# A change to a kernel

A Trainium2 kernel in raw Bass for eight cores. Each change is traced through the code before it is run; then its result is given, and at the end why.

## The inputs

The reference program's inputs, by name, type and shape, before any split over the cores:

~~~text
L0_attn_hidden_states: float32 [8, 2048, 1024]
L0_attn_Wq: float32 [256, 1024]
L0_attn_Wk: float32 [256, 1024]
L0_attn_Wv: float32 [1024, 1024]
L0_attn_Wo: float32 [1024, 1024]
L0_attn_g_weight: float32 [64]
L0_ffn_W1: float32 [4096, 1024]
L0_ffn_b1: float32 [4096]
L0_ffn_W2: float32 [1024, 4096]
L0_ffn_b2: float32 [1024]
~~~

## The kernel

This version passes the check below. Parts that the changes do not touch are left out, as marked.

~~~python
import contextlib
import math
import numpy as np
import concourse.bass as bass
import concourse.mybir as mybir
from concourse.bass_utils import run_bass_kernel_spmd
F32 = mybir.dt.float32
BF16 = mybir.dt.bfloat16
AF = mybir.ActivationFunctionType
ALU = mybir.AluOpType
AX = mybir.AxisListType.X
T = 2048
D = 1024
E = 64
FF = 4096
NT = 16
KD = 8
NI = 32
NJ = 32
SC = 1.0 / math.sqrt(32.0)
BI = 4.0 / math.sqrt(32.0)
KB = 1024
SBUF_BASE = 16512
EMPTIED_BY = {"q": "D", "k": "D", "qk": "D", "qg": "A", "qv": "AD", "s": "A",
              "vk": "AD", "v": "A", "kx": "A", "q2": "A", "vv": "A", "v1": "A", "t": "A",
              "wo": "D", "th": "D"}
TH_SLOT = 26
def ln_tile(i):
    return {0: 5, 1: 6, 2: 8, 3: 9}.get(i, i + 7 if i <= 8 else None)
LN_LATE = {0: 4, 2: 7, 4: 10}
def turned_first(i):
    t = ln_tile(i - 1) if i else None
    return () if t is None else (t,)
def turned_late(i):
    return (LN_LATE[i],) if i in LN_LATE else ()
def own_unit(n):
    if 16 <= n < 28:
        return ("kx", n)
    return ("v", n) if n % 16 == 15 else ("vk", n)
# ... lines 40 to 53 left out
def side_value(B):
    return {2: 18, 3: 22, 5: 26}[B]
def value_unit(n):
    if not 16 <= n < 28:
        return own_unit(n)
    m, r = divmod(n - 16, 4)
    return (("vv", n), ("vv", n - 1), ("qv", (2, 3, 5)[m]), ("v1", n))[r]
def square_unit(B):
    return ("qv" if B in (2, 3, 5) else "qg", B)
N_FIRST = 17
N_SETUP = 26
# ... lines 65 to 83 left out
UNITS = unit_table()
UID = {u: n for n, u in enumerate(UNITS)}
A_DONE = []
D_DONE = []
# ... lines 88 to 90 left out
PAIR_NO = [(n - UID[("s", 31)]) % 2 for n in range(len(UNITS))]
# ... lines 92 to 95 left out
LAST_ON_PAIR = [max([m for m in range(n) if PAIR_NO[m] == PAIR_NO[n]], default=None)
                for n in range(len(UNITS))]
LOADS = [("a1", n) for n in range(16)] + [("t1", n) for n in range(12)]
# ... lines 99 to 101 left out
LID = {x: n for n, x in enumerate(LOADS)}
STG = [n % 2 for n in range(28)] + [None] * (len(LOADS) - 28)
# ... lines 104 to 107 left out
ORD = [STG[:n + 1].count(STG[n]) for n in range(len(LOADS))]
GP_Q = {3: 1, 6: 2, 10: 3, 14: 4, 18: 5, 22: 6, 26: 7}
GP_LOADS = {8: [0, 1], 25: [16], 26: [17], 30: [18]}
# ... lines 111 to 114 left out
T_PE = 4
# ... lines 116 to 118 left out
def updates(i):
    return i + 1 if i < 15 else i
NU = 16
NG = 2 * NU
PRODUCTS = ("P1", "P7", "P5", "P6", "P2", "P4", "P3")
def up_order():
    order = []
    for g in range(NG):
        for name in PRODUCTS:
            if name not in ("P7", "P4"):
                order.append((g, name))
            elif g >= 2:
                order.append((g - 1, name))
        if g == 0:
            order += [(0, "P7"), (0, "P4")]
    return order + [(NG - 1, "P7"), (NG - 1, "P4")]
UP_NO = {x: n + 1 for n, x in enumerate(up_order())}
DOWN_NO = {}
for _q in (0, 1):
    for _b in ("C11", "C12", "C21", "C22"):
        DOWN_NO[(_q, _b)] = len(DOWN_NO) + 1
for _q in range(2, 8):
    for _b in ("P1", "P5", "P6", "P2", "P7", "P3", "P4"):
        DOWN_NO[(_q, _b)] = len(DOWN_NO) + 1
OUT = []
# ... lines 144 to 149 left out
COPIED = [n for n in range(32) if n // 4 not in (1, 7)]
COPY_NO = {n: k + 1 for k, n in enumerate(COPIED)}
def out_no(q, name):
    return 4 * q + [x[0] for x in OUT[4 * q:4 * q + 4]].index(name)
LAST_OF = {"C11": "P2", "C22": "P7", "C12": "P3", "C21": "P4"}
ROW_SUM_AT = {21: "T1", 23: "T2", 25: "T4", 27: "T3"}
SIGN_AT = {22: 0, 24: 1, 26: 2, 28: 3, 29: 4, 30: 5, 31: 6}
def build_program():
    nc = bass.Bass("TRN2", target_bir_lowering=False)
    x_d = nc.dram_tensor("x", [T, D], F32, kind="ExternalInput").ap()
    wqk_d = nc.dram_tensor("wqk", [2, 128, KD, 256], F32, kind="ExternalInput").ap()
    wv_d = nc.dram_tensor("wv", [2, KD, 128, 512], F32, kind="ExternalInput").ap()
    wo_d = nc.dram_tensor("wo", [KD, 2, 128, 512], F32, kind="ExternalInput").ap()
    g_d = nc.dram_tensor("g128", [128, 1], F32, kind="ExternalInput").ap()
    w1_d = nc.dram_tensor("w1r", [16, 4, 128, 512], F32, kind="ExternalInput").ap()
    b1_d = nc.dram_tensor("b1r", [128, 32], F32, kind="ExternalInput").ap()
    w2_d = nc.dram_tensor("w2r", [16, 4, 128, 512], F32, kind="ExternalInput").ap()
    b2_d = nc.dram_tensor("b2r", [1, D], F32, kind="ExternalInput").ap()
    out_d = nc.dram_tensor("out", [T, D], F32, kind="ExternalOutput").ap()
    h_scr = nc.dram_tensor("h_scr", [NJ, 128, 4, 256], BF16, kind="Internal").ap()
    def at(name, shape, dt, off_kb):
        return nc.alloc_sbuf_tensor_at(name, shape, dt,
                                       offset=SBUF_BASE + int(off_kb * KB))
# ... lines 173 to 178 left out
    tx = {("T1", 0): at("tx10", [128, 4, 4, 128], BF16, 60),
          ("T2", 0): at("tx20", [128, 4, 4, 128], BF16, 76),
          ("T4", 0): at("tx40", [128, 4, 4, 128], BF16, 200),
          ("T1", 1): at("tx11", [128, 4, 4, 128], BF16, 84),
          ("T2", 1): at("tx21", [128, 4, 4, 128], BF16, 88),
          ("T4", 1): at("tx41", [128, 4, 4, 128], BF16, 48)}
    hP = [at("hP0", [128, 4, 16, 2, 128], BF16, 148),
          at("hP1", [128, 4, 16, 2, 128], BF16, 116)]
    hst = at("hst", [128, 2, 1024], BF16, 80)
    s5 = at("s5", [128, 2, 512], F32, 180)
    u2 = at("u2", [128, 2, 512], F32, 184)
    stg2 = [at(f"sta{n}", [128, 2048], F32, kb) for n, kb in enumerate((100, 108, 188))]
    w2r_at = (188, 192, 196, 72, 100, 104, 108, 112, 76, 84, 88, 92, 96, 64, 68, 80)
    wr = [at(f"wr{u}", [128, 4, 512], BF16, kb) for u, kb in enumerate(w2r_at)]
    tw = {"T1": at("tw1", [128, 16, 512], BF16, 0),
          "T2": at("tw2", [128, 16, 512], BF16, 16),
          "T4": at("tw4", [128, 16, 512], BF16, 48)}
    hS = {"S1": at("hS1", [128, 16, 128], BF16, 200),
          "S2": at("hS2", [128, 16, 128], BF16, 184),
          "S4": at("hS4", [128, 16, 128], BF16, 32)}
    ds5 = at("ds5", [128, 512], F32, 180)
    du2 = at("du2", [128, 512], F32, 182)
    ob = at("ob", [128, 4, 512], F32, 36)
    ld = [at(f"ld{n}", [128, 512], F32, kb) for n, kb in enumerate((205.5, 44, 46))]
    rst = at("rst", [128, 3, D], F32, 64)
    wqk = at("wqk_sb", [128, 2, KD, 256], BF16, 76)
    wv = at("wv_sb", [128, 2, KD, 512], BF16, 84)
    xr = at("xr", [128, 4, D], F32, 60)
    xn_tm = at("xn_tm", [128, 2, D], BF16, 200)
    ident = at("ident", [128, 128], BF16, 196.25)
    hio = at("hio", [128, 8], F32, 48.25)
    htmp = at("htmp", [128, 8], F32, 48.5)
    hmask = at("hmask", [128, 8], F32, 48.75)
    wo = at("wo_sb", [128, KD, D], BF16, 100)
    yT = at("yT", [128, NT, KD, 128], BF16, 116)
    qblk = at("qblk", [128, 2, 8, 512], BF16, 148)
    qkT = at("qkT", [128, 2, 2, 512], BF16, 164)
    vk = at("vk", [128, 2, 1024], BF16, 168)
    v2 = at("v2", [128, 12, 512], BF16, 48)
    kf0 = at("kf0", [128, 2, 8, 8, 16], BF16, 172)
# ... lines 219 to 228 left out
    KX = at("KX", [128, 8, 64], BF16, 196.5)
# ... lines 230 to 236 left out
    C_G, C_EPS, C_BI, C_Z, C_O, C_J = 0, 1, 2, 3, 4, 12
# ... lines 238 to 240 left out
    C_ST = 80
    C_MV = 104
    C_SD = 108
    C_RC = 110
    C_SS = 112
    C_SR = 128
    C_RI = 144
    C_ONES = 256
    def cc(col, n=1):
        return consts[:, col:col + n]
    nc.const_aps.register(F32, 0.0, cc(C_Z))
    nc.const_aps.register(F32, 1.0, cc(C_O))
    pSS = nc.alloc_psum_tensor("pSS", [128, 1024], F32)
    pST = nc.alloc_psum_tensor("pST", [128, 1024], F32)
    pY = nc.alloc_psum_tensor("pY", [128, 1024], F32)
    pW = nc.alloc_psum_tensor("pW", [128, 1024], F32)
    def set_of(g):
        return (pSS, pST) if g == 0 or g % 2 else (pW, pY)
    def set_before(g):
        return {0: None, 1: 0, 2: None}.get(g, g - 2)
    def up_bank(g, name):
        v, w = set_of(g)
        return {"C11": v[:, 0:512], "C12": v[:, 512:1024],
                "C21": w[:, 0:512], "C22": w[:, 512:1024]}[name]
    def down_bank(q, name):
        v, w = (pSS, pST) if q % 2 else (pW, pY)
        return {"C11": v[:, 0:512], "C12": v[:, 512:1024],
                "C21": w[:, 0:512], "C22": w[:, 512:1024]}[name]
    def h_part(q, u, par, half):
        return hP[u // 8][:, q % 4, 2 * (u % 8) + par, half, :]
    def h_parts(q, jh, par, half):
        return hP[jh][:, q % 4, par:16:2, half, :]
    def bank(key, half=0):
        t = (pSS, pW, pY)[PAIR_NO[UID[key]]]
        return t[:, 512 * half:512 * half + 512]
    def banks(key):
        return (pSS, pW, pY)[PAIR_NO[UID[key]]][:]
    ctx = contextlib.ExitStack()
    def S(name):
        return ctx.enter_context(nc.semaphore(name))
    class Ring:
        def __init__(self, name, k):
            self.s = [S(f"{name}{n}") for n in range(k)]
        def inc(self, dma, i):
            dma.then_inc(self.s[i % len(self.s)], 16)
        def wait_done(self, e, i):
            e.wait_ge(*ring_done(self, i))
    dC = S("dC"); dB2 = S("dB2"); dX = Ring("dX", 4); dA2 = Ring("dA2", 3)
    dQK = [S("dQK0"), S("dQK1")]; dV0 = [S("dV0a"), S("dV0b")]; dV1 = [S("dV1a"), S("dV1b")]; dWO = S("dWO")
    dQS = S("dQS"); dQP = S("dQP"); dQR = S("dQR"); dLD = Ring("dLD", 3)
    dRS = Ring("dRS", 3); dO = Ring("dO", 4);
    dL = [S(f"dL{n}") for n in range(6)]
    sIO = S("sIO"); gMK = S("gMK"); sMS = S("sMS"); sSU = S("sSU")
    sLB = S("sLB"); sLA = S("sLA"); sLS = S("sLS"); sLR = S("sLR"); sXN = S("sXN")
    pWU = S("pWU"); pYD = S("pYD"); pU = S("pU")
    pYT = S("pYT"); pTH = S("pTH"); pT = S("pT"); pP = S("pP"); pD = S("pD"); pDU = S("pDU")
    aT = S("aT"); aYT = S("aYT"); aW = S("aW"); aYS = S("aYS"); aRS = S("aRS"); aS0 = S("aS0")
    sA1 = S("sA1"); sA1D = S("sA1D"); sA2 = [S("sA2a"), S("sA2d")]; sSG = S("sSG"); sRW = S("sRW"); aG = S("aG")
    aSD = S("aSD"); aS5 = S("aS5"); aU2 = S("aU2")
    aDS = S("aDS"); aE = S("aE"); aD5 = S("aD5"); aDU = S("aDU")
    dQM = S("dQM"); dW = S("dW"); dKF = S("dKF"); dRD = S("dRD"); dRC = S("dRC")
    dNM = S("dNM"); dS1 = S("dS1"); sTR = S("sTR"); sTH = S("sTH"); sTC = S("sTC")
    sT1 = S("sT1"); sT2 = S("sT2"); sTA = S("sTA")
    dRB = S("dRB");  dOE = S("dOE"); dRU = S("dRU")
    dC12 = S("dC12"); dC22 = S("dC22"); sTS = S("sTS")
    sWA = S("sWA"); sWS = S("sWS"); sTW = S("sTW"); sTWA = S("sTWA"); sHA = S("sHA")
    sH = {"S1": S("sH1"), "S2": S("sH2"), "S3": S("sH3"), "S4": S("sH4")}
    dHS = [S("dHS0"), S("dHS1")]; dHL = Ring("dHL", 16)
    class Waits:
        def __init__(self, e):
            self.e = e
            self.met = {}
        def unmet(self, pairs):
            return [(s, v) for s, v in pairs if self.met.get(s.name, 0) < v]
        def wait_ge(self, s, v):
            if self.unmet([(s, v)]):
                self.e.wait_ge(s, v)
                self.met[s.name] = v
        def ahead(self, *pairs):
            left = self.unmet(pairs)
            for s, v in left[:-1]:
                self.wait_ge(s, v)
            return left[-1] if left else None
        def on(self, ins, pair):
            if pair is not None and self.unmet([pair]):
                ins._wait_ge(*pair)
                self.met[pair[0].name] = pair[1]
            return ins
    def loaded(key):
        n = LID[key]
        return dL[STG[n]], 16 * ORD[n]
    def filled(key):
        return pWU, UID[key] + 1
    def emptied(key):
        pairs = []
        if "A" in EMPTIED_BY[key[0]]:
            pairs.append((aW, A_DONE[UID[key]]))
        if "D" in EMPTIED_BY[key[0]]:
            pairs.append((dW, D_DONE[UID[key]]))
        return pairs
    def left_by(key):
        m = LAST_ON_PAIR[UID[key]]
        return [] if m is None else emptied(UNITS[m])
    def turned_pair(t):
        return (aT, t + 1) if t < T_PE else emptied(("t", t))[0]
    def ring_done(ring, i):
        return ring.s[i % len(ring.s)], 16 * (i // len(ring.s) + 1)
    def made(g, name):
        return pP, UP_NO[(g, name)]
    def down_made(q, name):
        return pD, DOWN_NO[(q, name)]
    def unit_filled(e, key):
        e.wait_ge(*filled(key))
    def unit_emptied(e, key):
        for s, v in emptied(key):
            e.wait_ge(s, v)
    def q_ready(e, B):
        unit_emptied(e, ("qk" if B else "q", B))
    TURN = (pW, pSS, pST, pY)
    def product(e, g, name):
        e.wait_ge(pP, UP_NO[(g, name)])
    def down_product(e, q, name):
        e.wait_ge(pD, DOWN_NO[(q, name)])
    def evicted(e, q, name):
        e.wait_ge(dOE, out_no(q, name) + 1)
    def bank_left(e, q, name):
        n = out_no(q, name)
        if n in COPY_NO:
            e.wait_ge(aE, COPY_NO[n])
        else:
            e.wait_ge(dOE, n + 1)
    def turned(e, t):
        if t < T_PE:
            e.wait_ge(aT, t + 1)
        else:
            unit_emptied(e, ("t", t))
    Q_SHARE = 4
    def values(n):
        return v2[:, n - 16, :] if 16 <= n < 28 else vk[:, n % 2, 0:512]
    def q_block(e, B, heads, done):
        q_ready(e, B)
        for h in heads:
            e.dma_start(out=qblk[16 * h:16 * h + 16, B % 2, h, :],
                        in_=qkT[16 * h:16 * h + 16, B % 2, 0, :]).then_inc(done, 16)
    def sync_stream(e):
        def x_in(t):
            dX.inc(e.dma_start(out=xr[:, t % 4, :],
                               in_=x_d[t * 128:(t + 1) * 128, :]), t)
        def x_next(t):
            e.wait_ge(sXN, t + 1)
            if t == 0:
                e.wait_ge(dQK[0], 16)
            elif t <= 2:
                e.wait_ge(dV0[t - 1], 16)
            if t + 4 < NT:
                x_in(t + 4)
# ... lines 397 to 400 left out
        def q_raw(B):
            q_ready(e, B)
            for g in range(2):
                e.dma_start(out=qf1[64:128, B % 2, g, :],
                            in_=qkT[64 * g:64 * g + 64, B % 2, 0, :]).then_inc(dQR, 16)
        def res_out(c):
            unit_emptied(e, ("wo", 16 + c))
            dRS.inc(e.dma_start(out=out_d[c * 128:(c + 1) * 128, :],
                                in_=rst[:, c % 3, :]), c)
        for t in range(3):
# ... lines 411 to 415 left out
        for i in range(NI):
            if i and i in LN_LATE:
                x_next(LN_LATE[i])
            if ln_tile(i) is not None:
                x_next(ln_tile(i))
            if side_unit(i) is not None and side_unit(i)[0] == "qk":
                q_block(e, i // 4 + 1, range(8 - Q_SHARE), dQS)
                q_raw(i // 4 + 1)
# ... lines 424 to 427 left out
        def a2_in(n):
            if n >= 3:
                e.wait_ge(sA2[(n - 3) % 2], (n - 3) // 2 + 1)
            else:
                unit_filled(e, ("wo", 31))
            dA2.inc(e.dma_start(
                out=stg2[n % 3][:].rearrange("p (m f) -> p m f", m=4, f=512),
                in_=w2_d[n].rearrange("m p f -> p m f")), n)
        for n in range(16):
            a2_in(n)
        def row_in(n):
            name, t, dh = OUT[n]
            if n in (1, 2):
                e.wait_ge(sT2, 16)
            if n >= 3:
                e.wait_ge(dOE, n - 2)
            dLD.inc(e.dma_start(out=ld[n % 3][:],
                                in_=x_d[t * 128:(t + 1) * 128,
                                        dh * 512:(dh + 1) * 512]), n)
        unit_emptied(e, ("wo", 31))
        for n in range(32):
            row_in(n)
        for n in range(28, 32):
            dO.wait_done(e, n)
    def gp_stream(e):
        e.iota(tio[:].rearrange("p a b -> p (a b)"), [[1, 128]], base=0,
               channel_multiplier=-1,
               allow_small_or_imprecise_dtypes=True).then_inc(sIO, 1)
        e.iota(hio[:], [[-16, 8]], base=0, channel_multiplier=1,
               allow_small_or_imprecise_dtypes=True).then_inc(sIO, 1)
        e.iota(mio[:, 0, :], [[-8, 4]], base=0, channel_multiplier=1,
               allow_small_or_imprecise_dtypes=True).then_inc(sIO, 1)
        e.iota(mio[:, 1, :], [[-16, 4]], base=-64, channel_multiplier=1,
               allow_small_or_imprecise_dtypes=True).then_inc(sIO, 1)
        e.wait_ge(sSU, N_FIRST)
        e.memset(m1[:], 0.0).then_inc(sMS, 1)
        e.memset(kf1[:].rearrange("p a g t -> p (a g t)"), 1.0).then_inc(sMS, 1)
        e.memset(qf1[:].rearrange("p a g t -> p (a g t)"), 1.0).then_inc(sMS, 1)
        e.memset(qblk[:, 1, :, :].rearrange("p h t -> p (h t)").bitcast(F32),
                 0.0).then_inc(sMS, 1)
# ... lines 468 to 475 left out
        def wo_in(n):
            e.dma_start(
                out=wo[:, 2 * n:2 * n + 2, :].rearrange("p k (h f) -> p (k h) f",
                                                        h=2, f=512),
                in_=wo_d[2 * n:2 * n + 2].rearrange("k h p f -> p (k h) f")
            ).then_inc(dWO, 16)
        def load(n):
# ... lines 483 to 494 left out
            if kind == "t2" and u in (8, 9):
                product(e, NG - 1, "P4")
            src = w1_d[u] if kind in ("a1", "t1") else w2_d[u]
            e.dma_start(out=stg[STG[n]][:].rearrange("p (m f) -> p m f", m=4, f=512),
# ... lines 499 to 520 left out
        for par in range(2):
            e.wait_ge(dHS[par], 16 * NU)
        def h_back(q, part):
            down_product(e, q, "C22" if q < 2 else "P4")
            jh, j0 = part // 2, 8 * (part % 2)
            dHL.inc(e.dma_start(
                out=hP[jh][:, q, j0:j0 + 8, :, :].rearrange("p j h t -> p j (h t)"),
                in_=h_scr[16 * jh + j0:16 * jh + j0 + 8, :, q, :].rearrange(
                    "j p x -> p j x")), 4 * q + part)
        def final_out(n):
            name, t, dh = OUT[n]
            e.wait_ge(dOE, n + 1)
            dO.inc(e.dma_start(out=out_d[t * 128:(t + 1) * 128,
                                         dh * 512:(dh + 1) * 512],
                               in_=ob[:, n % 4, :], accum_op=ALU.add), n)
        for c in (13, 14, 15):
            dRS.wait_done(e, c)
        for n in range(32):
            final_out(n)
            if n in (7, 11, 15, 19):
                for part in range(4):
                    h_back(n // 4 - 1, part)
    def vec_stream(e):
        w = Waits(e)
        su = [0]
        def pub(ins):
            su[0] += 1
            ins.then_inc(sSU, 1)
        def fence():
            e.wait_ge(sSU, su[0])
        def ln_a(t):
            s6 = C_ST + 12 * (t % 2)
            w.on(e.bn_stats(cc(s6, 6), xr[:, t % 4, 0:512]),
                 ring_done(dX, t)).then_inc(sLB, 1)
            e.bn_stats(cc(s6 + 6, 6), xr[:, t % 4, 512:1024]).then_inc(sLB, 1)
            w.on(e.bn_aggr(cc(C_MV + 2 * (t % 2), 2), cc(s6, 12)),
                 (sLB, 2 * t + 2)).then_inc(sLA, 1)
        def ln_b(t):
            w.on(e.reciprocal(cc(C_RC + t % 2), cc(C_SD + t % 2)),
                 (sLS, t + 1)).then_inc(sLR, 1)
            free = []
            if t >= T_PE + 2:
                free = [filled(("t", t - 2))]
            elif t >= 2:
                free = [(pT, t - 1)]
            p = w.ahead(*free, (sLR, t + 1))
            w.on(e.tensor_scalar(xn_tm[:, t % 2, :], xr[:, t % 4, :],
                                 cc(C_MV + 2 * (t % 2)), cc(C_RC + t % 2),
                                 ALU.subtract, ALU.mult), p).then_inc(sXN, 1)
# ... lines 570 to 582 left out
        pub(e.scalar_tensor_tensor(hmask[:], hio[:], 15.0, htmp[:], ALU.is_le,
                                   ALU.mult))
        pub(e.tensor_reduce(Bh[:], Ix[:, :, 0:16], AX, ALU.add))
        pub(e.tensor_copy(L0[:, :, 0, :], Ix[:, :, 0:16]))
        ixw = Ix[:, :, 1:17]
# ... lines 588 to 629 left out
        def empty_first(kind, half):
            w.on(e.tensor_copy(qkT[:, 0, half, :], bank((kind, 0))),
                 filled((kind, 0))).then_inc(dW, 1)
        def empty_qk(B):
            w.on(e.tensor_copy(qkT[:, B % 2, :, :].rearrange("p a t -> p (a t)"),
                               banks(("qk", B))), filled(("qk", B))).then_inc(dW, 1)
        def empty_kx(n):
            key = own_unit(n)
            if key[0] == "vk":
                w.on(e.tensor_copy(vk[:, n % 2, 512:1024], bank(key, 1)),
                     filled(key)).then_inc(dW, 1)
        def empty_v(B):
            w.on(e.tensor_copy(values(side_value(B)), bank(("qv", B), 1)),
                 filled(("qv", B))).then_inc(dW, 1)
# ... lines 644 to 672 left out
        def rms_and_scale(i):
            b = i % 2
            ri = cc(C_RI + 8 * b, 8)
            w.on(e.reciprocal(ri, cc(C_SR + 8 * b, 8)), (aRS, i + 1)).then_inc(dRC, 1)
            turned_out = [(pYT, i - 1)] if i >= 2 else []
            p = w.ahead(*turned_out, (dRC, i + 1))
            w.on(e.tensor_tensor(
                ytm[:, b, :].rearrange("p (h f) -> p h f", h=8, f=E),
                pY[:, 512 * b:512 * b + 512].rearrange("p (h f) -> p h f", h=8, f=E),
                ri.unsqueeze(2).broadcast_to([128, 8, E]), ALU.mult), p).then_inc(dNM, 1)
        def square_sums(i):
            b = i % 2
            w.on(e.tensor_reduce(cc(C_SS + 8 * b, 8),
                                 ysq[:].rearrange("p (h f) -> p h f", h=8, f=E),
                                 AX, ALU.add), (aYS, i + 1)).then_inc(dRD, 1)
        def empty_wo(i):
            c = i - 16
            sent = [ring_done(dRS, c - 3)] if c >= 3 else [(dB2, 16)]
            p = w.ahead(*sent, filled(("wo", i)))
            w.on(e.tensor_tensor(rst[:, c % 3, :], banks(("wo", i)), b2bc[:],
                                 ALU.add), p).then_inc(dW, 1)
        def abs_sum(key, col):
            w.on(e.tensor_reduce(cc(col), stg[STG[LID[key]]][:], AX, ALU.add,
                                 apply_absolute_value=True), loaded(key)).then_inc(sA1D, 1)
        def sum_part(i):
            if i in A1_SLOT and A1_SLOT.index(i) in A1_DVE:
                n = A1_SLOT.index(i)
                abs_sum(("a1", n), C_A1 + n)
        def abs_sum2(n):
            w.on(e.tensor_reduce(cc(C_A2 + n), stg2[n % 3][:], AX, ALU.add,
                                 apply_absolute_value=True),
                 ring_done(dA2, n)).then_inc(sA2[1], 1)
        def threshold(src, n, col):
            e.tensor_scalar(cc(C_TH), src, 1.0 / (FF * D), 1e-8, ALU.mult,
                            ALU.max).then_inc(sTH, 1)
            e.wait_ge(sTH, n + 1)
            e.tensor_scalar(cc(col), cc(C_TH), 0.5, None, ALU.mult).then_inc(sTC, 1)
            e.tensor_scalar(cc(col + 1), cc(C_TH), -0.5, None,
                            ALU.mult).then_inc(sTC, 1)
            e.wait_ge(sTC, 2 * n + 2)
        tern = [0]
        def ternary(dst, key, col, done, part=slice(0, 2048)):
            src = stg[STG[LID[key]]][:, part]
            dst = dst[:, part]
            w.on(e.tensor_single_scalar(dst, src, cc(col + 1), ALU.is_lt),
                 loaded(key)).then_inc(sTA, 1)
            tern[0] += 1
            last = w.on(e.scalar_tensor_tensor(dst, src, cc(col), dst, ALU.is_gt,
                                               ALU.subtract), (sTA, tern[0]))
            if part.stop == 2048:
                last.then_inc(done, 1)
        def ternary1(u, part=slice(0, 2048)):
            if u == 1:
                unit_filled(w, own_unit(31))
            if u == 2:
                for c in (13, 14, 15):
                    dRS.wait_done(w, c)
            if u >= 3:
                product(w, 2 * (u - 3) + 1, "P4")
            ternary(w1c[u % 3][:, 0:4, :].rearrange("p m f -> p (m f)"),
                    ("t1", u), C_T1, sT1, part)
        def sums1(u):
            c = w1c[u % 3]
            w.on(e.tensor_tensor(c[:, 4, :], c[:, 2, :], c[:, 3, :], ALU.add),
                 (sT1, u + 1)).then_inc(sWA, 1)
            w.on(e.tensor_tensor(c[:, 5, :], c[:, 4, :], c[:, 0, :], ALU.subtract),
                 (sWA, 2 * u + 1)).then_inc(sWA, 1)
            e.tensor_tensor(c[:, 2, :], c[:, 0, :], c[:, 2, :], ALU.subtract)
            w.on(e.tensor_tensor(c[:, 6, :], c[:, 1, :], c[:, 5, :], ALU.subtract),
                 (sWA, 2 * u + 2)).then_inc(sWS, 1)
        def ternary2(u):
            p = w.ahead(loaded(("t2", u)), (sSG, u + 1))
            dst = wr[u][:].rearrange("p j f -> p (j f)")
            w.on(e.scalar_tensor_tensor(dst, stg[STG[LID[("t2", u)]]][:], cc(C_T2), dst,
                                        ALU.is_gt, ALU.min), p).then_inc(sT2, 1)
        def row_sum(name, p):
# ... lines 749 to 763 left out
            w.on(e.tensor_tensor(out, x, y, ALU.subtract),
                 (sTS, no) if no not in (0, 4) else None).then_inc(sTS, 1)
        def add12(g):
            p = w.ahead((aU2, g + 1), made(g, "P3"))
            b = up_bank(g, "C12")
            w.on(e.tensor_tensor(b, b, u2[:, g % 2, :], ALU.add), p).then_inc(dC12, 1)
        def add22(g):
            m = set_before(g)
            read = [(aG, 2 * m + 2)] if m is not None else []
            p = w.ahead(*read, (aS5, g + 1), made(g, "P7"))
            w.on(e.tensor_tensor(up_bank(g, "C22"), up_bank(g, "C21"), s5[:, g % 2, :],
                                 ALU.add), p).then_inc(dC22, 1)
        empty_first("q", 0)
        p, = emptied(("q", 0))
# ... lines 778 to 783 left out
        for i in range(NI):
            B = i // 4
# ... lines 786 to 828 left out
            if i == TH_SLOT - 1:
                e.wait_ge(sA1, len(A1_ACT))
                e.wait_ge(sA1D, len(A1_DVE))
                e.tensor_reduce(cc(C_S1), cc(C_A1, 16), AX, ALU.add).then_inc(sTR, 1)
            if i == TH_SLOT:
                unit_filled(w, ("th", 0))
# ... lines 835 to 851 left out
        for g in range(2, NG):
# ... lines 853 to 864 left out
            if g == 20:
                e.wait_ge(sA2[0], 8)
                e.wait_ge(sA2[1], 8)
                e.tensor_reduce(cc(C_S2), cc(C_A2, 16), AX, ALU.add).then_inc(sTR, 1)
            if g == 21:
                e.wait_ge(pTH, 1)
# ... lines 871 to 891 left out
        def own_sum(ins):
            hs[0] += 1
            ins.then_inc(sHA, 1)
        def sums_h(q, name):
            if q >= 4:
                for part in range(4):
                    dHL.wait_done(e, 4 * (q - 4) + part)
            if q > 2:
                down_product(e, q - 1, {"S1": "P5", "S2": "P6", "S4": "P3",
                                        "S3": "P6"}[name])
            e.wait_ge(sHA, hs[0])
            for jh in range(2):
                a11, a12 = (h_parts(q, jh, par, 0) for par in range(2))
                a21, a22 = (h_parts(q, jh, par, 1) for par in range(2))
                s1, s2, s4 = (hS[k][:, 8 * jh:8 * jh + 8, :] for k in ("S1", "S2", "S4"))
                if name == "S1":
                    ins = e.tensor_tensor(s1, a21, a22, ALU.add)
                elif name == "S2":
                    ins = e.tensor_tensor(s2, s1, a11, ALU.subtract)
                elif name == "S3":
                    ins = e.tensor_tensor(a21, a11, a21, ALU.subtract)
                else:
                    ins = e.tensor_tensor(s4, a12, s2, ALU.subtract)
                own_sum(ins)
            e.wait_ge(sHA, hs[0])
            e.sem_inc(sH[name], 1)
        done = 0
        for u in range(len(SIGN_AT), NU):
            ternary2(u)
            while done < 2 * (u - 7):
# ... lines 922 to 924 left out
        for name in ("S1", "S2", "S3", "S4"):
            sums_h(2, name)
        for u in range(NU):
            sums2(u, "T4")
        def out_part(n):
            q = n // 4
            name, t, dh = OUT[n]
            r = ob[:, n % 4, :]
            if n in COPY_NO:
                full = [(aE, COPY_NO[n])]
            else:
                full = [ring_done(dO, n - 4), down_made(q, name if q < 2 else LAST_OF[name])]
            src = r if n in COPY_NO else down_bank(
                q, "C21" if q >= 2 and name == "C22" else name)
            if q >= 2 and name in ("C22", "C12"):
                kept, done, no = ((ds5, aD5, 1) if name == "C22" else (du2, aDU, 2))
                p = w.ahead((done, q - 1), *full)
                w.on(e.tensor_tensor(r, src, kept[:], ALU.add), p).then_inc(dRU, 1)
                full = [(dRU, 2 * (q - 2) + no)]
                src = r
            p = w.ahead(ring_done(dLD, n), *full)
            w.on(e.tensor_tensor(r, src, ld[n % 3][:], ALU.add), p).then_inc(dOE, 1)
        for n in range(4):
            out_part(n)
            for u in range(4 * n, 4 * n + 4):
                sums2(u, "T3")
        for n in range(4, 8):
            out_part(n)
        for q in range(2, 8):
            more = q + 1 < 8
            if more:
                sums_h(q + 1, "S1")
                sums_h(q + 1, "S2")
                sums_h(q + 1, "S3")
            out_part(4 * q)
            out_part(4 * q + 1)
            out_part(4 * q + 2)
            if more:
                sums_h(q + 1, "S4")
            out_part(4 * q + 3)
    def sca_stream(e):
        w = Waits(e)
        w.wait_ge(sSU, 4)
        e.activation(cc(C_J), cc(C_Z), AF.Sqrt)
        def ln_sqrt(t):
            w.on(e.activation(cc(C_SD + t % 2), cc(C_MV + 2 * (t % 2) + 1), AF.Sqrt,
                              bias=cc(C_EPS)), (sLA, t + 1)).then_inc(sLS, 1)
        def empty_own(n):
            key = own_unit(n)
            if key[0] in ("vk", "v"):
                ins = e.copy(vk[:, n % 2, 0:512], bank(key))
            else:
                ins = e.copy(vk[:, n % 2, 512:1024], bank(key))
            w.on(ins, filled(key)).then_inc(aW, 1)
        def empty_turned(t):
            w.on(e.copy(xnT[:, t, :, :].rearrange("p k f -> p (k f)"),
                        banks(("t", t))), filled(("t", t))).then_inc(aW, 1)
        def features_q(n):
            w.on(e.activation(qf0[:, n % 2, :, :].rearrange("p h f -> p (h f)"),
                              banks(("q2", n)), AF.Square),
                 filled(("q2", n))).then_inc(aW, 1)
# ... lines 986 to 999 left out
        def rms_sqrt(i):
            w.on(e.activation(cc(C_SR + 8 * (i % 2), 8), cc(C_SS + 8 * (i % 2), 8),
                              AF.Sqrt, scale=1.0 / E, bias=cc(C_EPS)),
                 (dRD, i + 1)).then_inc(aRS, 1)
        def abs_sum(key, col, done):
            buf = stg[STG[LID[key]]][:]
            w.on(e.activation(buf, buf, AF.Abs, accum_out=cc(col)),
                 loaded(key)).then_inc(done, 1)
        def sum_part(i):
            if i in A1_SLOT and A1_SLOT.index(i) in A1_ACT:
                n = A1_SLOT.index(i)
                abs_sum(("a1", n), C_A1 + n, sA1)
        def empty_y(i):
            w.on(e.mul(yT[:, i % 16, 4 * (i // 16):4 * (i // 16) + 4, :].rearrange(
                           "p b t -> p (b t)"),
                       pY[:, 512 * (i % 2):512 * (i % 2) + 512], cc(C_G)),
                 (pYT, i + 1)).then_inc(aYT, 1)
        def turn_out(t):
            w.on(e.copy(xnT[:, t, :, :].rearrange("p k f -> p (k f)"),
                        TURN[t][:]), (pT, t + 1)).then_inc(aT, 1)
# ... lines 1020 to 1063 left out
        def seed(g):
            free = []
            if g == 2:
                free = emptied(("wo", 30))
            elif g:
                free = [(aG, 2 * set_before(g) + 2)]
            p = w.ahead(*free, made(g, "P1"))
            w.on(e.copy(up_bank(g, "C21"), up_bank(g, "C11")), p).then_inc(aSD, 1)
        def keep5(g):
            p = w.ahead(*([(dC22, g - 1)] if g >= 2 else []), made(g, "P5"))
            w.on(e.copy(s5[:, g % 2, :], up_bank(g, "C12")), p).then_inc(aS5, 1)
        def keep_u2(g):
            p = w.ahead(*([(dC12, g - 1)] if g >= 2 else []), made(g, "P6"))
            w.on(e.copy(u2[:, g % 2, :], up_bank(g, "C21")), p).then_inc(aU2, 1)
        def gelu(g, par):
            u, p = g // 2, g % 2
# ... lines 1080 to 1090 left out
        def abs_sum2(n):
            buf = stg2[n % 3][:]
            w.on(e.activation(buf, buf, AF.Abs, accum_out=cc(C_A2 + n)),
                 ring_done(dA2, n)).then_inc(sA2[0], 1)
        def sign2(u):
            if u == 0:
# ... lines 1097 to 1099 left out
            if u == 3:
                for c in (13, 14, 15):
                    dRS.wait_done(w, c)
            if u in (4, 5):
                w.wait_ge(sT2, 4)
# ... lines 1105 to 1108 left out
            if u == 15:
                for par in range(2):
                    w.wait_ge(dHS[par], 16 * NU)
            w.on(e.activation(wr[u][:].rearrange("p j f -> p (j f)"),
                              stg[STG[LID[("t2", u)]]][:], AF.Sign,
                              bias=cc(C_T2)), loaded(("t2", u))).then_inc(sSG, 1)
        def spill(g, par):
            if g % 2:
                e.wait_ge(aG, 2 * g + 1 + par)
                e.dma_start(out=h_scr[g - 1 + par].rearrange("p k x -> p (k x)"),
                            in_=hst[:, par, :]).then_inc(dHS[par], 16)
        def copy_out(n):
            q = n // 4
            name = OUT[n][0]
            p = w.ahead(ring_done(dO, n - 4) if n >= 4 else (sT2, 16),
                        down_made(q, name if q < 2 else LAST_OF[name]))
            src = "C21" if q >= 2 and name == "C22" else name
            w.on(e.copy(ob[:, n % 4, :], down_bank(q, src)), p).then_inc(aE, 1)
        seed(0)
        keep5(0)
# ... lines 1129 to 1157 left out
        for q in range(2, 8):
# ... lines 1159 to 1163 left out
            else:
                w.wait_ge(dC22, NG)
            w.on(e.copy(ds5[:], down_bank(q, "C12")), down_made(q, "P5")).then_inc(aD5, 1)
            if q > 2:
                evicted(w, q - 1, "C12")
            w.on(e.copy(du2[:], down_bank(q, "C21")), down_made(q, "P6")).then_inc(aDU, 1)
            for n in range(4 * q, 4 * q + 4):
                if q < 7:
                    copy_out(n)
    def ten_stream(e):
        w = Waits(e)
        def proj_q_or_k(dst, B, o, p=None):
            hf, t0 = B // 4, 4 * (B % 4)
            for kd in range(KD):
                mm = w.on(e.matmul(dst, wqk[:, hf, kd, o:o + 128],
                                   xnT[:, t0:t0 + 4, kd, :],
                                   start=(kd == 0), stop=(kd == KD - 1)), p)
            return mm
        def proj_v(dst, n, free=()):
            hf, c = n // 16, n % 16
            p = w.ahead(*((sem, 16) for sem in (dV0, dV1)[hf]), turned_pair(c), *free)
            for kd in range(KD):
                mm = w.on(e.matmul(dst, xnT[:, c, kd, :], wv[:, hf, kd, :],
                                   start=(kd == 0), stop=(kd == KD - 1)), p)
            return mm
# ... lines 1189 to 1201 left out
        def spread_q(n):
            key = ("q2", n)
            B, c4 = n // 4, n % 4
            p = w.ahead(*emptied(("qk" if B else "q", B)), *left_by(key))
            for h in range(8):
                mm = w.on(e.matmul(banks(key)[:, 128 * h:128 * h + 128],
                                   L0[:, h, :, :].rearrange("p o i -> p (o i)"),
                                   qkT[:, B % 2, 0, 128 * c4:128 * c4 + 128],
                                   start=True, stop=True), p)
            mm.then_inc(pWU, 1)
        def turn(dst, t, free=()):
            p = w.ahead((sXN, t + 1), *free)
            for kd in range(KD):
                mm = w.on(e.matmul(dst[:, 128 * kd:128 * kd + 128],
                                   xn_tm[:, t % 2, 128 * kd:128 * kd + 128], ident[:],
                                   start=True, stop=True), p)
            return mm
        def turn_y(i):
            for k in range(4):
                mm = w.on(e.matmul(pY[:, 512 * (i % 2) + 128 * k:512 * (i % 2) + 128 * k + 128],
                                   ytm[:, i % 2, 128 * k:128 * k + 128], ident[:],
                                   start=True, stop=True), (dNM, i + 1))
            mm.then_inc(pYT, 1)
        def turn_unit(t):
            turn(banks(("t", t)), t, left_by(("t", t))).then_inc(pWU, 1)
        def first(kind, o):
            p = w.ahead((dQK[0], 16), turned_pair(3))
            proj_q_or_k(bank((kind, 0)), 0, o, p).then_inc(pWU, 1)
# ... lines 1230 to 1287 left out
        def y_within(i):
            b = i % 2
            yb = pY[:, 512 * b:512 * b + 512]
            for h in range(8):
                mm = w.on(e.matmul(yb[:, E * h:E * h + E], Am[:, b, h, :],
                                   values(i)[:, E * h:E * h + E], start=False, stop=True,
                                   skip_group_check=True), (gMK, i + 1))
            mm.then_inc(pYD, 1)
# ... lines 1296 to 1309 left out
        def proj_out(i):
            key = ("wo", i)
            c = i - 16
            free = [] if i == 30 else left_by(key)
            p = w.ahead((dWO, 64), (aYT, 32 if i == 30 else i + 1), *free)
            for dh in range(2):
                for k in range(KD):
                    mm = w.on(e.matmul(bank(key, dh), yT[:, c, k, :],
                                       wo[:, k, 512 * dh:512 * dh + 512],
                                       start=(k == 0), stop=(k == KD - 1)), p)
            mm.then_inc(pWU, 1)
# ... lines 1321 to 1326 left out
        for i in range(NI):
# ... lines 1328 to 1358 left out
            if i == TH_SLOT:
                p = w.ahead(*left_by(("th", 0)), (sTR, 1))
                w.on(e.matmul(bank(("th", 0))[:, 0:1], consts[:, C_ONES:C_ONES + 128],
                              cc(C_S1), start=True, stop=True), p).then_inc(pWU, 1)
        def up(g, name):
            u, p = g // 2, g % 2
            m = set_before(g)
            waits = []
            if name == "P1":
                waits = [(sT1, u + 1)]
                if g == 0:
                    waits += emptied(("s", 31))
                elif g == 2:
                    waits += emptied(("wo", 31))
                else:
                    waits += [(aG, 2 * m + 1)]
            elif name == "P5":
                waits = [(sWS, u + 1)]
                if g < 2:
                    waits += [(sTS, 4 * g + 4)]
            elif name == "P4":
                waits = [(dC22, g + 1)]
            elif name == "P6":
                waits = [(aSD, g + 1)]
            elif name == "P3":
                waits = [(aS5, g + 1)]
            elif name == "P7":
                waits = [(aU2, g + 1)]
            elif name == "P2" and g == 21:
                w.wait_ge(aG, 2 * m + 2)
                w.wait_ge(sTR, 2)
                e.matmul(up_bank(g, "C22")[:, 0:1], consts[:, C_ONES:C_ONES + 128],
                         cc(C_S2), start=True, stop=True).then_inc(pTH, 1)
            dst = up_bank(g, {"P1": "C11", "P2": "C11", "P5": "C12", "P3": "C12",
                              "P6": "C21", "P7": "C21", "P4": "C21"}[name])
            blk = {"P1": 0, "P2": 1, "P3": 6, "P4": 3, "P5": 4, "P6": 5, "P7": 2}[name]
            a, b = slice(8 * p, 8 * p + 4), slice(8 * p + 4, 8 * p + 8)
            last = w.ahead(*waits)
            for kd in range(4):
                if name == "P1":
                    rows = xnT[:, a, kd, :]
                elif name == "P2":
                    rows = xnT[:, a, 4 + kd, :]
                elif name == "P3":
                    rows = xnT[:, b, 4 + kd, :]
                elif name == "P7":
                    rows = xnT[:, b, kd, :]
                else:
                    rows = tx[({"P5": "T1", "P6": "T2", "P4": "T4"}[name], p)][:, :, kd, :]
                mm = w.on(e.matmul(dst, w1c[u % 3][:, blk, 128 * kd:128 * kd + 128], rows,
                                   start=(kd == 0 and name in ("P1", "P5")),
                                   stop=(kd == 3), skip_group_check=True), last)
            mm.then_inc(pP, 1)
        for g in range(NG):
            for name in PRODUCTS:
                if name not in ("P7", "P4"):
                    up(g, name)
                elif g >= 2:
                    up(g - 1, name)
            if g == 0:
# ... lines 1419 to 1421 left out
                proj_out(30)
                up(0, "P4")
                proj_out(31)
        up(NG - 1, "P7")
        def plain(q, u):
            last = w.ahead((sT2, u + 1),
                           *([(aG, 2 * NG - 2 + 2 * q)] if u == 0 else []))
            for par in range(2):
                for half in range(2):
                    for dh in range(2):
                        name = (("C11", "C12"), ("C21", "C22"))[half][dh]
                        mm = w.on(e.matmul(down_bank(q, name), h_part(q, u, par, half),
                                           wr[u][:, 2 * par + dh, :],
                                           start=(u == 0 and par == 0),
                                           stop=(u == NU - 1 and par == 1),
                                           skip_group_check=True), last)
                        if u == NU - 1 and par == 1:
                            mm.then_inc(pD, 1)
            if q == 1 and u < NU - 1:
                mm.then_inc(pDU, 1)
        for blk in range(4):
            for q in range(2):
                for u in range(4 * blk, 4 * blk + 4):
                    plain(q, u)
                    if q == 0 and u == 0:
                        up(NG - 1, "P4")
        def down(q, name):
            if name == "P1":
                bank_left(w, q - 2, "C11")
                if q >= 4:
                    for part in range(4):
                        dHL.wait_done(w, 4 * (q - 4) + part)
            elif name == "P5":
                bank_left(w, q - 2, "C12")
                w.wait_ge(sH["S1"], q - 1)
            elif name == "P6":
                w.wait_ge(aDS, q - 1)
                w.wait_ge(sH["S2"], q - 1)
            elif name == "P7":
                w.wait_ge(aDU, q - 1)
                w.wait_ge(sH["S3"], q - 1)
            elif name == "P3":
                w.wait_ge(aD5, q - 1)
                w.wait_ge(sH["S4"], q - 1)
            elif name == "P4":
                bank_left(w, q, "C22")
            dst = down_bank(q, {"P1": "C11", "P2": "C11", "P5": "C12", "P3": "C12",
                                "P6": "C21", "P7": "C21", "P4": "C21"}[name])
            for u in range(NU):
                p = None
                if q == 2 and name in ("P6", "P7", "P4"):
                    p = (sTW, u + 1 + {"P6": 0, "P4": 16, "P7": 32}[name])
                elif q == 2 and name == "P5":
                    p = (sTWA, u + 1)
                cols = {"P1": wr[u][:, 0, :], "P2": wr[u][:, 2, :], "P3": wr[u][:, 3, :],
                        "P7": wr[u][:, 1, :], "P5": tw["T1"][:, u, :],
                        "P6": tw["T2"][:, u, :], "P4": tw["T4"][:, u, :]}[name]
                rows = {"P1": h_part(q, u, 0, 0), "P2": h_part(q, u, 1, 0),
                        "P4": h_part(q, u, 1, 1), "P7": h_part(q, u, 0, 1),
                        "P5": hS["S1"][:, u, :], "P6": hS["S2"][:, u, :],
                        "P3": hS["S4"][:, u, :]}[name]
                mm = w.on(e.matmul(dst, rows, cols,
                                   start=(u == 0 and name in ("P1", "P5")),
                                   stop=(u == NU - 1), skip_group_check=True), p)
            mm.then_inc(pD, 1)
        for q in range(2, 8):
            for name in ("P1", "P5", "P6", "P2", "P7", "P3", "P4"):
                down(q, name)
    with ctx:
        with nc.Block() as block:
            block.sync(sync_stream)
            block.tensor(ten_stream)
            block.vector(vec_stream)
            block.scalar(sca_stream)
            block.gpsimd(gp_stream)
    return nc
def kernel(L0_attn_hidden_states, L0_attn_Wq, L0_attn_Wk, L0_attn_Wv,
           L0_attn_Wo, L0_attn_g_weight, L0_ffn_W1, L0_ffn_b1, L0_ffn_W2,
           L0_ffn_b2):
    def f32(a):
        return np.asarray(a, dtype=np.float32)
    def packed(a):
        return np.ascontiguousarray(a)
# ... lines 1505 to 1510 left out
    g128 = packed(np.tile(f32(L0_attn_g_weight), 2).reshape(128, 1))
# ... lines 1512 to 1527 left out
~~~

## The check

Each version is built for the chip and then run in the instruction-level simulator with its race detector on. The run must end, and the outputs must be finite and agree with the reference within bounds. A version can fail by a data race, a semaphore race, a deadlock, NaN or inf, wrong values, a read of memory that it has not written, or a refusal by the build. The simulator fills memory that was never written with NaN and refuses most reads of bytes that still belong to an earlier tile. The race detector takes semaphore waits and drains, with what follows from them, as order. Queue order serves between TensorE's matmuls and transposes, except in the row-tile case below; on another engine it does not order a compute instruction's write after an earlier compute instruction's read, whatever the distance. It also counts as data races, when nothing orders them, two engines on one PSUM bank and 32-partition quadrant, reads included; two matmuls from different row tiles of one tiling mode into one bank and quadrant; and two Pool instructions in which different Q7 cores both read or both write the same 16 partitions, the cores being counted from each operand's start partition. A wait on an engine's compute instruction covers its earlier compute instructions. Most reads of SBUF or PSUM bytes last written under another tensor's name are refused, padding included.

## Change 1, to the kernel above

~~~diff
--- before.py
+++ after.py
@@ -200,6 +200,7 @@
     du2 = at("du2", [128, 512], F32, 182)
     ob = at("ob", [128, 4, 512], F32, 36)
     ld = [at(f"ld{n}", [128, 512], F32, kb) for n, kb in enumerate((205.5, 44, 46))]
+    la = at("la", [128, 512], F32, 148)
     rst = at("rst", [128, 3, D], F32, 64)
     wqk = at("wqk_sb", [128, 2, KD, 256], BF16, 76)
     wv = at("wv_sb", [128, 2, KD, 512], BF16, 84)
@@ -306,6 +307,7 @@
     sWA = S("sWA"); sWS = S("sWS"); sTW = S("sTW"); sTWA = S("sTWA"); sHA = S("sHA")
     sH = {"S1": S("sH1"), "S2": S("sH2"), "S3": S("sH3"), "S4": S("sH4")}
     dHS = [S("dHS0"), S("dHS1")]; dHL = Ring("dHL", 16)
+    dLA = S("dLA"); sLX = S("sLX"); dOL = S("dOL"); dOS = [S("dOS0"), S("dOS1")]
     class Waits:
         def __init__(self, e):
             self.e = e
@@ -375,6 +377,9 @@
         else:
             unit_emptied(e, ("t", t))
     Q_SHARE = 4
+    def last_block(cols):
+        name, t, dh = OUT[31]
+        return out_d[t * 128:(t + 1) * 128, dh * 512 + cols.start:dh * 512 + cols.stop]
     def values(n):
         return v2[:, n - 16, :] if 16 <= n < 28 else vk[:, n % 2, 0:512]
     def q_block(e, B, heads, done):
@@ -447,8 +452,18 @@
         unit_emptied(e, ("wo", 31))
         for n in range(32):
             row_in(n)
-        for n in range(28, 32):
+            if n == 29:
+                dRS.wait_done(e, 15)
+                down_product(e, 4, "P4")
+                e.dma_start(out=la[:], in_=last_block(slice(0, 512))).then_inc(dLA, 16)
+        for hf in range(2):
+            cols = slice(256 * hf, 256 * hf + 256)
+            e.wait_ge(dOL, hf + 1)
+            e.dma_start(out=last_block(cols), in_=ob[:, 3, cols]).then_inc(dOS[hf], 16)
+        for n in range(28, 31):
             dO.wait_done(e, n)
+        for hf in range(2):
+            e.wait_ge(dOS[hf], 16)
     def gp_stream(e):
         e.iota(tio[:].rearrange("p a b -> p (a b)"), [[1, 128]], base=0,
                channel_multiplier=-1,
@@ -535,7 +550,7 @@
                                in_=ob[:, n % 4, :], accum_op=ALU.add), n)
         for c in (13, 14, 15):
             dRS.wait_done(e, c)
-        for n in range(32):
+        for n in range(31):
             final_out(n)
             if n in (7, 11, 15, 19):
                 for part in range(4):
@@ -958,10 +973,18 @@
                 sums_h(q + 1, "S3")
             out_part(4 * q)
             out_part(4 * q + 1)
+            if not more:
+                p = w.ahead((dLA, 16), ring_done(dLD, 31))
+                w.on(e.tensor_tensor(la[:], la[:], ld[1][:], ALU.add), p).then_inc(sLX, 1)
             out_part(4 * q + 2)
             if more:
                 sums_h(q + 1, "S4")
-            out_part(4 * q + 3)
+                out_part(4 * q + 3)
+        for hf in range(2):
+            cols = slice(256 * hf, 256 * hf + 256)
+            p = w.ahead(ring_done(dO, 27), (sLX, 1), (pD, DOWN_NO[(7, "P4")] + hf))
+            w.on(e.tensor_tensor(ob[:, 3, cols], down_bank(7, "C21")[:, cols],
+                                 la[:, cols], ALU.add), p).then_inc(dOL, 1)
     def sca_stream(e):
         w = Waits(e)
         w.wait_ge(sSU, 4)
@@ -1445,6 +1468,15 @@
                     plain(q, u)
                     if q == 0 and u == 0:
                         up(NG - 1, "P4")
+        def last_product():
+            bank_left(w, 7, "C22")
+            for hf in range(2):
+                out = slice(256 * hf, 256 * hf + 256)
+                for u in range(NU):
+                    mm = e.matmul(down_bank(7, "C21")[:, out], h_part(7, u, 1, 1),
+                                  tw["T4"][:, u, out], start=False,
+                                  stop=(u == NU - 1), skip_group_check=True)
+                mm.then_inc(pD, 1)
         def down(q, name):
             if name == "P1":
                 bank_left(w, q - 2, "C11")
@@ -1486,7 +1518,10 @@
             mm.then_inc(pD, 1)
         for q in range(2, 8):
             for name in ("P1", "P5", "P6", "P2", "P7", "P3", "P4"):
-                down(q, name)
+                if (q, name) == (7, "P4"):
+                    last_product()
+                else:
+                    down(q, name)
     with ctx:
         with nc.Block() as block:
             block.sync(sync_stream)
~~~

### Trace

**Step 1. The diff, hunk by hunk.**
- `la`: a new SBUF tensor, [128, 512] F32, 2 KiB per partition at 148 KB.
- New semaphores `dLA`, `sLX`, `dOL`, `dOS[0..1]`.
- `last_block(cols)`: the DRAM block of `OUT[31]`, restricted to some columns.
- Sync stream: after `row_in(29)` it loads `la` from `out_d`. At the end it stores `ob[:, 3, cols]` in two 256-column halves and waits `dO` for 28 to 30 and `dOS`.
- Pool: `final_out` now runs for n = 0 to 30.
- Vector: for q = 7, `la += ld[1]`. `out_part(31)` is replaced by two half adds from `down_bank(7, "C21")` into `ob[:, 3, cols]`.
- Tensor: `last_product` replaces `down(7, "P4")`. It makes two passes over 256 columns each, with one `pD` increment per pass.

**Step 2. Do the bytes of `la` belong to something live?** `hP0` is [128, 4, 16, 2, 128] BF16 at 148, so each of its four slots is 16·2·128·2 = 8192 bytes. `la` covers 148 to 150 KB, inside slot 0. `h_part` uses slot `q % 4`, so slot 0 serves q = 0 and q = 4; q = 5, 6, 7 use slots 1, 2, 3. `h_back` fills slots 0 to 3 once each, for n = 7, 11, 15, 19. The load of `la` follows `down_product(e, 4, "P4")`, the last reader of slot 0. Vector's `sums_h(4, ...)`, including the in-place S3, comes earlier through the `sH` waits of `down(4, ...)`. The `h_back` DMAs come earlier through `dHL.wait_done` in `down(4, "P1")`. Nobody reads slot 0 later. The bytes are free.

**Step 3. Is the residual in DRAM complete when `la` reads it?** `dRS` has three semaphores, so `dRS.wait_done(e, 15)` covers c = 15 and its own residue class. Could chunk 13 or 14 be outstanding? `ternary1(2)` on Vector waits for c = 13, 14, 15 before its `sT1` increment, Tensor waits `sT1` in `up(g, "P1")`, and pD of (4, "P4") comes after. Chunks 0 to 12 are waited for in `empty_wo` before unit ("wo", 31) empties. The definition of `OUT` is left out, but every chunk is covered, so the value of t does not matter.

**Step 4. `la` and `ld[1]` on Vector.** 31 % 3 = 1, and `ring_done(dLD, 31)` is 16·11 = 176; n = 1, 4, ..., 31 are eleven loads. `row_in(31)` waits `dOE` ≥ 29, which `out_part(28)` gives, and 28 is the earlier user of `ld[1]`. The add waits `(dLA, 16)` as well. Both inputs are SBUF starting at partition 0, so the quadrants agree. `sLX` reaches 1 and the half adds wait for it.

**Step 5. Can the sync queue block itself?** `row_in(29)` waits `dOE` ≥ 27, and `out_part(26)` belongs to q = 6. By then (4, "P4") has long finished, so the added waits do not close a cycle. `row_in(30)` waits `dOE` ≥ 28, from `out_part(27)`, which needs only `ld[0]`. No cycle appears.

**Step 6. Counts after removing n = 31.** `dOE` now ends at 31. Its printed waiters need at most 30 for `bank_left(w, 7, "C22")` if C22 is the second of its four, and at most 31 in `final_out(30)`. `dO` slot 3 for n = 27 needs 16·7 = 112, which n = 3, 7, ..., 27 supply. `DOWN_NO[(7, "P4")]` = 8 + 42 = 50; the first half brings `pD` to 50 and the second to 51. No other wait uses 51.

**Step 7. Is the last product itself right?** The old P4 wrote `rows = h_part(q, u, 1, 1)` and `tw["T4"][:, u, :]` into C21 with `start=False`. The new loops do the same for columns 0:256 and then 256:512, u = 0 to 15 each. Each half adds onto its own columns, and with `start=False` throughout no bit clearing happens. `bank_left(w, 7, "C22")` stays. Dropping the `p` waits is harmless, as they applied to q == 2 only.

**Step 8. What runs beside the first half add?** `down_bank(7, "C21")` takes the odd pair, so it is `pST[:, 0:512]`: 512 fp32, 2048 bytes, exactly one PSUM bank, on 128 partitions. The two halves are columns 0:256 and 256:512 of that same bank.

On Tensor, at hf = 0 the matmul of u = 15 carries `mm.then_inc(pD, 1)`, giving 50. The next instruction is the matmul of hf = 1, u = 0, writing `pST[:, 256:512]`. Between them stands no wait: `mm = e.matmul(...)` in `last_product` takes none, and `bank_left` comes only once, before the loop.

On Vector, at hf = 0 the add waits `ring_done(dO, 27)`, `(sLX, 1)` and `(pD, 50)`, then reads `pST[:, 0:256]`. That release comes when half 0 has finished, with the 16 matmuls of half 1 queued.

Does some line order this read against those matmuls? Vector's later wait `(pD, 51)` belongs to hf = 1 and follows the read. Tensor never waits for `dOL`. Nothing separates the read from matmuls u = 0 to 15 of half 1.

**Step 9. Do disjoint columns save it?** The Trainium skill's PSUM page says two engines on one bank and quadrant at once collide, even at disjoint columns of the bank, and that guarding has to be by bank and quadrant. Both accesses cover all four quadrants. The overlap is unordered, so it counts as a race in the check.

**Step 10. The remaining stores.** At hf = 1 the add waits 51, after all matmuls, so it is clean. The stores from `ob[:, 3, cols]` wait `dOL` 1 and 2, and follow the read of `out_d` through `dLA`. Each half has its own `dOS`. `ob` slot 3 is guarded by `dO` 27. These hold.

**Step 11. Weighing.** Byte reuse, counts and the deadlock question all close. One fault stands: Vector's read of the first half of C21's bank while Tensor writes the second half into the same bank, with no ordering line. It does not depend on hidden lines. The forecast is that the race detector reports a PSUM bank conflict on `pST` between the hf = 0 add and the second-half matmuls.

Verdict before the run: it fails with a data race (chance of passing: 3 in 100).

### Result

The version failed with a data race.

~~~text
PsumBankConflict: PSUM bank conflict (core 0): DVE READ(pST) and the earlier PE WRITE(pST) both use PSUM bank 2, partitions 0-31, and nothing orders them: the earlier instruction is PE instruction #3968 and engine DVE is only synchronized with PE instructions through #3952.
Prior Instruction I-4499 :  PE Matmult out=[dt.float32@pST_set+256:[[1024, 128], [1, 256]]] in=[dt.bfloat16@tw4_87_set+7936:[[8192, 128], [1, 256]], dt.bfloat16@hP1_62_set+16256:[[16384, 128], [1, 128]]] start_tensor_calc=False stop_tensor_calc=True tile_size=(128, 128) tile_position=(0, 0)  update:S[pD]++1
Current Instruction I-5665 : DVE TensorTensor wait:S[pD]>=50 out=[dt.float32@ob_93_set+1536:[[2048, 128], [1, 256]]] in=[dt.float32@pST_set:[[1024, 128], [1, 256]], dt.float32@la_97_set:[[512, 128], [1, 256]]] op=AluOpType.add  update:S[dOL]++1
~~~

## Trying a fix

Step 8 found it: I-5665 reads pST columns 0:256 after pD 50 (PE #3952), while I-4499 (#3968, `pST_set+256`) is the sixteenth unordered matmul of half 1 in bank 2. Half 1 needs the idle C22 bank, keeping the overlap.

~~~diff
--- before.py
+++ after.py
@@ -983,6 +983,11 @@
         for hf in range(2):
             cols = slice(256 * hf, 256 * hf + 256)
-            p = w.ahead(ring_done(dO, 27), (sLX, 1), (pD, DOWN_NO[(7, "P4")] + hf))
-            w.on(e.tensor_tensor(ob[:, 3, cols], down_bank(7, "C21")[:, cols],
+            if hf:
+                e.tensor_tensor(la[:, cols], down_bank(7, "C21")[:, cols],
+                                la[:, cols], ALU.add).then_inc(sLX, 1)
+            p = w.ahead(ring_done(dO, 27), (sLX, hf + 1),
+                        (pD, DOWN_NO[(7, "P4")] + hf))
+            w.on(e.tensor_tensor(ob[:, 3, cols],
+                                 down_bank(7, ("C21", "C22")[hf])[:, cols],
                                  la[:, cols], ALU.add), p).then_inc(dOL, 1)
     def sca_stream(e):
@@ -1474,6 +1479,7 @@
                 out = slice(256 * hf, 256 * hf + 256)
                 for u in range(NU):
-                    mm = e.matmul(down_bank(7, "C21")[:, out], h_part(7, u, 1, 1),
-                                  tw["T4"][:, u, out], start=False,
+                    mm = e.matmul(down_bank(7, ("C21", "C22")[hf])[:, out],
+                                  h_part(7, u, 1, 1), tw["T4"][:, u, out],
+                                  start=(hf == 1 and u == 0),
                                   stop=(u == NU - 1), skip_group_check=True)
                 mm.then_inc(pD, 1)
~~~

Half 1 now starts a fresh sum in bank 3, whose last reader, q = 1, precedes the `dOE` wait of `bank_left`. The earlier C21 sum is folded into `la` after pD 50, when Tensor has left bank 2; `sLX` 2 and pD 51 guard the final add. Each add has one PSUM input. The risks are a left-out use of bank 3 and the changed rounding order, both small. Chance of passing: 91 in 100.

The patched version passed the check.

The pass confirms that half 1 in the bank of C22, with the earlier C21 sum folded into `la`, ends the conflict and keeps values within bounds; the patched version was not run on a chip. The patch cures the fault: no wait was added on TensorE, and half 0's add may still run beside half 1's matmuls. It costs Vector one more 256-column add and changes the order of rounding. The hunks were not tested alone.

## Why change 1 failed

The deciding rule, in the message and on the Trainium skill's PSUM page, is bank × quadrant: disjoint columns do not help. In the passing kernel one P4 product raised `pD` once, after its last matmul, and `out_part(31)` waited for it.

A chip can be harmed too, where the two accesses overlap in time: that page gives `PSUM_COLLISION`, status 1004 and mostly wrong data for colliding reads. This version on a chip: not run.

The trace in hindsight. Step 8 decided it, and step 9 supplied the rule.

Step 5 has false words: it says `out_part(27)` "needs only `ld[0]`". It also waits `(aE, COPY_NO[n])`, and `COPY_NO[27]` is 24, since `COPIED` omits blocks 1 and 7. That leaves the finding untouched.

The other counts hold on recounting: 8192 bytes per slot, 176, 112, 50 and 51. Step 6 rests on the left-out `OUT` order ("if C22 is the second of its four"). The failing run stopped at the half-0 add and so did not settle the later stores. The patched version keeps the lines of those stores, and it passed to the end.

To carry over. When a product is split so that a reader starts on the first part while the matmuls of the second run, check that the parts lie in different PSUM banks (or quadrants), because disjoint columns of one bank still collide.
